# A change to a kernel

A Trainium2 kernel in raw Bass. Each change is traced through the code before it is run; then its result is given, and at the end why.

## The inputs

From the reference program:

~~~python
kernel_name = 'mk_macaron_d1_jaxref_r8_eb19ef'
_drawn_inputs = setup_inputs
def setup_inputs(seed: int=0):
    np.random.seed(seed)
    _w = jnp.asarray
    def _L0_attn_setup():
        import jax, jax.numpy as jnp
        import numpy as np
        B, T, C, H = (4, 256, 128, 16)
        D = C // H
        SCALE = float(np.sqrt(C / H))
        key = jax.random.key(seed)
        ks = jax.random.split(key, 6)
        s = 0.02
        return {'X': jax.random.normal(ks[0], (B, T, C), dtype=jnp.float32), 'Wq': jax.random.normal(ks[1], (C, C), dtype=jnp.float32) * s, 'Wk': jax.random.normal(ks[2], (C, C), dtype=jnp.float32) * s, 'Wv': jax.random.normal(ks[3], (C, C), dtype=jnp.float32) * s, 'Wo': jax.random.normal(ks[4], (C, C), dtype=jnp.float32) * s, 'bo': jax.random.normal(ks[5], (C,), dtype=jnp.float32) * s}
    _L0_attn_in = _L0_attn_setup()
    def _L0_ffn_setup():
        import jax, jax.numpy as jnp
        import numpy as np
        BLOCK = 16
        _GRID = jnp.array([0.0, 0.5, 1.0, 1.5, 2.0, 3.0, 4.0, 6.0], dtype=jnp.float32)
        _MID = jnp.array([0.25, 0.75, 1.25, 1.75, 2.5, 3.5, 5.0], dtype=jnp.float32)
        def fp4_quant_dequant(x):
            shape = x.shape
            xb = x.reshape(shape[:-1] + (shape[-1] // BLOCK, BLOCK))
            scale = jnp.max(jnp.abs(xb), axis=-1, keepdims=True) / 6.0
            scale = jnp.maximum(scale, jnp.float32(1e-12))
            xn = xb / scale
            idx = jnp.searchsorted(_MID, jnp.abs(xn))
            q = _GRID[idx] * jnp.sign(xn) * scale
            return q.reshape(shape)
        def fp4_linear(x, w):
            xq = fp4_quant_dequant(x)
            wq = fp4_quant_dequant(w)
            return jnp.einsum('bsk,nk->bsn', xq, wq)
        key = jax.random.key(seed)
        k1, k2, k3, k4 = jax.random.split(key, 4)
        H, I = (128, 352)
        x = jax.random.normal(k1, (4, 512, H), dtype=jnp.float32)
        w_gate = jax.random.normal(k2, (I, H), dtype=jnp.float32) * 0.02
        w_up = jax.random.normal(k3, (I, H), dtype=jnp.float32) * 0.02
        w_down = jax.random.normal(k4, (H, I), dtype=jnp.float32) * 0.02
        return {'x': x, 'w_gate': w_gate, 'w_up': w_up, 'w_down': w_down}
    _L0_ffn_in = _L0_ffn_setup()
    _d = {'L0_attn_X': _L0_attn_in['X'], 'L0_attn_Wq': _L0_attn_in['Wq'], 'L0_attn_Wk': _L0_attn_in['Wk'], 'L0_attn_Wv': _L0_attn_in['Wv'], 'L0_attn_Wo': _L0_attn_in['Wo'], 'L0_attn_bo': _L0_attn_in['bo'], 'L0_ffn_w_gate': _L0_ffn_in['w_gate'], 'L0_ffn_w_up': _L0_ffn_in['w_up'], 'L0_ffn_w_down': _L0_ffn_in['w_down']}
    _x0 = _d['L0_attn_X']
    _d['L0_attn_X'] = jax.random.normal(jax.random.fold_in(jax.random.key(seed), 1), (16, 256, 128), dtype=_x0.dtype)
    del _x0
    return _d
def setup_inputs(seed=0):
    import zlib
    import numpy as np
    out = dict(_drawn_inputs(seed))
    spreads = {}
    factors = {'L0_attn_Wq': 8.0,
     'L0_attn_Wk': 8.0,
     'L0_attn_Wv': 7.223,
     'L0_attn_Wo': 7.073,
     'L0_ffn_w_gate': 5.66,
     'L0_ffn_w_up': 5.501,
     'L0_ffn_w_down': 5.522}
    for name, (base, spread) in spreads.items():
        noise = np.random.default_rng([zlib.crc32(name.encode()), seed]).standard_normal(out[name].shape)
        drawn = base * np.exp(spread * noise) if base else spread * noise
        out[name] = jnp.asarray(drawn.astype(out[name].dtype))
    for name, factor in factors.items():
        out[name] = (out[name] * factor).astype(out[name].dtype)
    return out
~~~

## The kernel

This version passes the check below. Parts that the changes do not touch are left out, as marked.

~~~python
from contextlib import ExitStack
import numpy as np
import concourse.bass as bass
from concourse import mybir
F32 = mybir.dt.float32
BF16 = mybir.dt.bfloat16
I16 = mybir.dt.int16
ALU = mybir.AluOpType
ACT = mybir.ActivationFunctionType
AX_X = mybir.AxisListType.X
P = 128
T = 256
NT = T // P
H = 16
D = 8
BLOCK = 16
# ... lines 17 to 30 left out
SCALE_MIN = 1e-12
# ... lines 32 to 34 left out
QSTEPS = 8
QEXPS = 6
NORMED = 4
FFN_LAG = {step: lag for lag, steps in enumerate((
    "lnS",
    "lnV lnN",
    "xq xr",
    "xT gu0 h0 gu1 h1",
    "hq hr",
    "",
# ... lines 45 to 52 stand in the diff
HALF_STEPS = 9
ATT_LAG = {step: lag for lag, steps in enumerate((
    "lnS lnA lnE",
    "lnN bias xT xTc qk c1 split c2",
    "third stack v",
    "",
    "S0 S1 S2 S3 S4 S5 S6 S7 S8 S9 S10 S11",
    "nmS nm ST0 ST1 ST2 ST3 ST4",
    "ST5 ST6 ST7 ST8 ST9 ST10 ST11 AV0 AV1 AV2 AV3 oc0 oc1",
    "oT0 oT1 n0 n1 yT yTc wo wa sS sA sE",
)) for step in steps.split()}
ATT_ORDER = """
nmS ST5 S0 oT0 third  ST6 lnN n0 S1  ST7 nm S2 stack  ST8 S3 AV0 AV1 bias
ST9 oc0 oT1 xT n1 S4  ST10 xTc lnS S5  ST11 lnA S6 yT  ST0 yTc lnE S7 qk wo
ST1 c1 wa S8  ST2 split S9 AV2 AV3  ST3 c2 oc1 sS S10 v  ST4 sA S11 sE
""".split()
# ... lines 69 to 74 left out
FFN_TURN = " ".join(f"f.{step}" for step in FFN_ORDER)
WARM = """
f.hT0 f.xT lnN f.hT1 f.xq f.gu0 xT xTc f.lnV f.gu1 qk c1 third f.hq f.h0 f.h1 lnS lnA split lnE f.xr f.lnS f.dn0 f.hr f.lnN f.dn1 v c2 stack
"""
FIRST_SCORES = """
third f.hT0 f.xT lnN f.hT1 f.xq f.gu0 xT xTc f.gu1 qk c1 f.dn0 f.dn1 f.hq f.h0 f.h1 split f.hr f.xr v c2 stack
"""
FIRST_REST = "f.hT0 f.hT1 f.dn0 f.dn1 f.hq f.hr"
REST_TRANSPOSES = "f.hT0 f.hT1 f.dn0 f.dn1"
REST_SCORES = "S0 S1 S2 lnS S3 f.hT0 S4 lnA S5 f.hT1 S6 lnE S7 f.dn0 S8 f.dn1 S9 S10 S11"
FULL = " ".join(ATT_ORDER)
FFN_TO_ATT = [(13, None, FFN_TURN), (14, 0, WARM), (15, 1, WARM), (16, 2, WARM), (17, 3, WARM), (18, 4, FIRST_SCORES),
# ... lines 87 to 102 stand in the diff
WOVEN_THIRDS = 3
# ... lines 104 to 110 stand in the diff
AV_BANK = "ot0"
SERIES = {k: (k, 0, 1) for k in ("xT", "qk", "v", "nm", "yT", "wo")}
SERIES.update({f"oT{j}": ("oT", j, NT) for j in range(NT)})
SERIES.update({f"S{c}": ("S", c, CHUNKS) for c in range(CHUNKS)})
SERIES.update({f"ST{c}": ("ST", c, CHUNKS) for c in range(CHUNKS)})
SERIES.update({f"AV{g}": ("AV", g, GROUPS) for g in range(GROUPS)})
def count(step, b):
    name, n, length = SERIES[step]
    return name, length * b + n + 1
def bank_user_before(step, it, batches):
    at = ATT_ORDER.index(step)
    users = [s for s in ATT_ORDER if ATT_BANK.get(s) == ATT_BANK[step]]
    earlier = [s for s in users if ATT_ORDER.index(s) < at][::-1]
    later = [s for s in users if ATT_ORDER.index(s) >= at][::-1]
    if not isinstance(it, int):
        s, back = (earlier[0], 0) if earlier else (later[0], 1)
        return s, it - back - ATT_LAG[s]
    for back in range(it + 1):
        for s in (earlier if back == 0 else users[::-1]):
            if 0 <= it - back - ATT_LAG[s] < batches:
                return s, it - back - ATT_LAG[s]
    return None
def first(b, n):
    return isinstance(b, int) and b < n
def in_tail(c, b):
    return isinstance(b, int) and (b, c) in TAIL
# ... lines 137 to 148 left out
def copied_by_vector(step, b):
    return isinstance(b, int) and b in VECTOR_COPIES[step]
def wait_apart(eng, semaphore, n, passed):
    eng.wait_ge(semaphore, n)
    if not isinstance(n, int):
        eng.sem_inc(passed, 1)
class Pipeline:
    def __init__(self, order, lag, unroll, batches, steps, end=None):
        self.order, self.lag, self.unroll, self.batches, self.steps = order, lag, unroll, batches, steps
        depth = max(lag.values())
# ... lines 159 to 161 left out
    def step(self, name, it, turn):
        b = it - self.lag[name]
        if name in self.steps and not (isinstance(it, int) and not 0 <= b < self.batches):
            self.steps[name](b, (turn - self.lag[name]) % self.unroll, it)
# ... lines 166 to 169 left out
        for it in its:
# ... lines 171 to 196 left out
        for it in {turn[n] for turn in turns} - {None}:
            for step, lag in pipeline.lag.items():
                assert (pipeline is ffn, it, step) in woven or not 0 <= it - lag < pipeline.batches, (it, step)
def macaron_kernel(nc, X, Wq, Wk, Wv, Wo, bo, Wg, Wu, Wd, out):
    NB, _, C = X.shape
    I = Wg.shape[0]
    KT = -(-I // P)
# ... lines 204 to 212 left out
    with ctx:
        def sb(name, shape, dt=F32, home=ctx):
            return home.enter_context(nc.sbuf_tensor(name, shape, dt))
        def sem(name):
            return ctx.enter_context(nc.semaphore(name))
# ... lines 218 to 230 left out
        class QuantBuffers:
            def __init__(self, n, m, turns, home=ctx):
                self.m, self.blocks = m, m // BLOCK
                self.amax, self.inv = (sb(f"{n}_{k}", [P, m // BLOCK], F32, home) for k in ("amax", "inv"))
# ... lines 235 to 240 left out
                self.step = sem(f"{n}_step")
                self.magic_ready = sem(f"{n}_magic_ready")
                self.ready = sem(f"{n}_ready")
        class NormBuffers:
            def __init__(self, n, turns, kept=1):
# ... lines 246 to 252 left out
                self.step = sem(f"{n}_step")
                self.rstd_ready = sem(f"{n}_rstd_ready")
                self.mean_neg_ready = sem(f"{n}_mean_neg_ready")
                self.shift_ready = sem(f"{n}_shift_ready")
                self.out_ready = sem(f"{n}_out_ready")
        wn = 3 * KT * P
        weights_only = ExitStack()
        w_raw = sb("w_raw", [P, wn], home=weights_only)
        wn_gu = 2 * KT * P
        wquant = QuantBuffers("w", wn_gu, 1, weights_only)
        dquant = QuantBuffers("wd", wn - wn_gu, 1, weights_only)
# ... lines 264 to 266 left out
        fln = NormBuffers("fln", 2)
        f_sum, f_squares, f_unused = sb("f_sum", [P, NT]), sb("f_squares", [P, NT]), sb("f_unused", [P, 2 * NT, C], BF16)
        xquant = QuantBuffers("xq", NT * C, 2)
        hquant = QuantBuffers("hq", NT * I, 2)
# ... lines 271 to 275 left out
        gln = NormBuffers("gln", 0, NB)
# ... lines 277 to 288 left out
        yT = sb("yT", [P, T])
# ... lines 290 to 297 left out
        def ffn_pipeline(base, steps):
            if base:
                return Pipeline(FFN2_ORDER, FFN2_LAG, FFN_UNROLL, NB, steps)
            return Pipeline(FFN_ORDER, FFN_LAG, FFN_UNROLL, NB, steps, FFN1_END)
        class FfnBanks:
            def __init__(self, gate, up, xT, hT, dn):
                self.gate, self.up, self.xT, self.hT, self.dn = gate, up, xT, hT, dn
        ffn1_ps = FfnBanks(gate=(s0, s2), up=(s1, st0), xT=st1, hT=at0, dn=ot0)
        ffn2_ps = FfnBanks(gate=(s0, at1), up=(s1, s2), xT=at1, hT=st0, dn=st1)
        X_CHUNKS = [(0, 2), (2, 6), (6, NB)]
        x_loaded = [sem(f"x_loaded{i}") for i in range(len(X_CHUNKS))]
        w_cleared, w_loaded, wd_loaded, wa_loaded, bias_loaded = (
            sem("w_cleared"), sem("w_loaded"), sem("wd_loaded"), sem("wa_loaded"), sem("bias_loaded"))
        v_cleared = sem("v_cleared")
# ... lines 312 to 317 stand in the diff
        silu_ready = [sem(f"gu{j}_silu_ready") for j in range(NT)]
        h_ready = [sem(f"gu{j}_h_ready") for j in range(NT)]
        hT_filled = [sem(f"hT{j}_filled") for j in range(NT)]
        hT_read = [sem(f"hT{j}_read") for j in range(NT)]
        dn_filled, x_ready = sem("dn_filled"), sem("x_ready")
        series = sorted({name for name, _, _ in SERIES.values()})
        filled = {k: sem(f"{k}_filled") for k in series}
        taken = {k: sem(f"{k}_taken") for k in series}
        parts1_ready, parts2_ready, parts3_ready = (
            sem("parts1_ready"), sem("parts2_ready"), sem("parts3_ready"))
        parts_stored, stacks_loaded, bias_added = sem("parts_stored"), sem("stacks_loaded"), sem("bias_added")
        nm_step, nm_loaded, masked, inv_ready = sem("nm_step"), sem("nm_loaded"), sem("masked"), sem("inv_ready")
        stored = sem("stored")
        last_step, last_ready, last_filled, last_x = sem("last_step"), sem("last_ready"), sem("last_filled"), sem("last_x")
        LAST = NB - 1
# ... lines 333 to 338 stand in the diff
        passed_sp, passed_pool, passed_dve, passed_pe = sem("passed_sp"), sem("passed_pool"), sem("passed_dve"), sem("passed_pe")
        CONSTS = 8
        block = ctx.enter_context(nc.Block())
        @block.sync
        def _(sp):
            def load_x(n):
                lo, hi = X_CHUNKS[n]
                sp.dma_start(x_all[:, lo:hi], x_dram[:, lo:hi]).then_inc(x_loaded[n], 16)
            load_x(0)
            raw = w_raw[:, :].rearrange("p (t c) -> p t c", c=P)
# ... lines 349 to 352 left out
            sp.dma_start(w_raw[:, wn_gu:wn_gu + I], Wd).then_inc(wd_loaded, 16)
# ... lines 354 to 356 left out
            for j in range(NT):
                sp.dma_start(bias2[:, j, :], bo.rearrange("(o c) -> o c", o=1).to_broadcast([P, C])).then_inc(bias_loaded, 16)
            words = v_stack_words.shape[2]
            sp.wait_ge(consts, 7)
            sp.dma_start(v_stack_words, zeros_bf[:, 0:HG, :].rearrange("p h k -> p (h k)").unsqueeze(1)
                         .to_broadcast([P, v_stack_words.shape[1], words])).then_inc(v_cleared, 16)
            sp.wait_ge(ones_ready, 1)
            sp.dma_start(k_stack[QROWS:SROWS, :, :, :].rearrange("p s h t -> p (s h) t"),
                         ones[:, :].unsqueeze(1).to_broadcast([PARTS, ATT_UNROLL * H, T])).then_inc(ones_stacked, 16)
            for stack, rows, ready, steps in ((q_stack, mask_q, mask_q_ready, MASK_RUN + 1), (k_stack, mask_k, mask_k_ready, MASK_RUN + 2)):
                sp.wait_ge(ready, steps)
                sp.dma_start(stack[SROWS:ROWS, :, :, :].rearrange("p s h t -> p (s h) t"),
                             rows[:, :].unsqueeze(1).to_broadcast([MASK_ROWS, ATT_UNROLL * H, T])).then_inc(masks_stacked, 16)
            def stack(b, s, it):
# ... lines 371 to 384 left out
                sp.dma_start(q_stack[QROWS:SROWS, s].rearrange("p h t -> p (h t)").rearrange("p (n w) -> p n w", w=width),
                             zeros_bf[0:PARTS].rearrange("p h k -> p (h k)").unsqueeze(1)
                             .to_broadcast([PARTS, H * T // width, width])).then_inc(stacks_loaded, 16)
# ... lines 388 to 392 left out
            att = Pipeline(ATT_ORDER, ATT_LAG, ATT_UNROLL, NB, {"stack": stack, "nm": load_nm})
# ... lines 394 to 396 left out
            with sp.Fori(0, LAST, 1) as b:
                wait_apart(sp, x_ready, b + NB + 1, passed_sp)
# ... lines 399 to 404 left out
        def _(pool):
# ... lines 406 to 416 left out
            def inverse_std(ln, n):
                pool.wait_ge(ln.step, LNSTEPS * (n + 1))
                nc.gpsimd.tensor_tensor(ln.mean_neg[:, :], ln.mv[:, :, 0], minus_one[:, :], ALU.mult).then_inc(ln.mean_neg_ready, 1)
                at = n
                if ln.kept == 1:
                    at = 0
                    if not first(n, 1):
                        pool.wait_ge(ln.out_ready, NT * n)
                nc.gpsimd.tensor_tensor(ln.rstd[:, at, :], ln.var_eps[:, :], half_power[:, :], ALU.pow).then_inc(ln.rstd_ready, 1)
                pool.wait_ge(ln.rstd_ready, n + 1)
                pool.wait_ge(ln.mean_neg_ready, n + 1)
                nc.gpsimd.tensor_tensor(ln.shift[:, at, :], ln.mean_neg[:, :], ln.rstd[:, at, :], ALU.mult).then_inc(ln.shift_ready, 1)
            def rescale(q, n, s):
                pool.wait_ge(q.step, QSTEPS * (n + 1))
# ... lines 431 to 443 stand in the diff
                    if not first(b, 1):
                        wait_apart(pool, f_squares_ready, NT * b, passed_pool)
                        wait_apart(pool, fln.shift_ready, b, passed_pool)
                    nc.gpsimd.tensor_scalar(fln.mean_neg[:, :], f_sum[:, :], -1.0 / C, None, ALU.mult).then_inc(fln.mean_neg_ready, 1)
                def x_inverse_std(b, s, it):
                    wait_apart(pool, f_squares_ready, NT * (b + 1), passed_pool)
                    nc.gpsimd.tensor_scalar(fln.var_eps[:, :], f_squares[:, :], 1.0 / C, EPS, ALU.mult, ALU.add).then_inc(f_var_ready, 1)
                    pool.wait_ge(f_var_ready, b + 1)
                    if not first(b, 1):
                        pool.wait_ge(fln.out_ready, NT * b)
                    nc.gpsimd.tensor_tensor(fln.rstd[:, 0, :], fln.var_eps[:, :], half_power[:, :], ALU.pow).then_inc(fln.rstd_ready, 1)
                    pool.wait_ge(fln.rstd_ready, b + 1)
                    nc.gpsimd.tensor_tensor(fln.shift[:, 0, :], fln.mean_neg[:, :], fln.rstd[:, 0, :], ALU.mult).then_inc(fln.shift_ready, 1)
                def x_rescale(b, s, it):
                    if base or not first(b, 2):
                        pool.wait_ge(f_xT_filled, b + base - 1)
                    rescale(xquant, b + base, s)
                def h_rescale(b, s, it):
                    if base or not first(b, 2):
# ... lines 463 to 473 stand in the diff
                pool.wait_ge(parts2_ready, b + 1)
                if first(b, WOVEN_THIRDS):
                    pool.wait_ge(hquant.step, QSTEPS * (b + BEHIND_EXPS) + QEXPS)
                nc.gpsimd.tensor_tensor(qk_parts[:, s % PART_TURNS, 2, :], qk_rest[:, :], qk_parts[:, s % PART_TURNS, 1, :],
                                        ALU.subtract).then_inc(parts3_ready, 1)
            def bias(b, s, it):
                pool.wait_ge(aln.out_ready, NT * (b + 1))
# ... lines 481 to 490 left out
            ffn1, ffn2 = ffn(0, ffn1_ps), ffn(NB, ffn2_ps)
# ... lines 492 to 514 left out
            pool_steps = {"lnE": lambda b, s, it: inverse_std(aln, b), "sE": lambda b, s, it: inverse_std(gln, b), "third": third_parts, "bias": bias}
            pool_steps.update({f"ST{c}": mask(c) for c in range(CHUNKS)})
            all_phases(pool, ffn1, Pipeline(ATT_ORDER, ATT_LAG, ATT_UNROLL, NB, pool_steps), ffn2, {}, 4)
        @block.scalar
        def _(act):
            def norm_apply(ln, by, turn, n, b, out_used):
# ... lines 521 to 524 left out
                for j in range(NT):
                    nc.scalar.activation(ln.out[:, turn, C * j:C * j + C], x_all[:, b, j, :], ACT.Identity,
                                         scale=by.rstd[:, at, j:j + 1], bias=by.shift[:, at, j:j + 1]).then_inc(ln.out_ready, 1)
            def magic(q, n):
                act.wait_ge(q.step, QSTEPS * n + QEXPS)
                nc.scalar.activation(q.magic[:, :], q.exps[:, :], ACT.Copy, scale=MAGIC_MUL, bias=MAGIC_ADD).then_inc(q.magic_ready, 1)
            def ffn(base, ps):
                def magic_weights(b, s, it):
                    if not base and first(b, 1):
                        magic(wquant, 0)
                    elif not base and first(b, 2):
                        magic(dquant, 0)
                def h_magic(b, s, it):
                    if not alone(b):
                        magic(xquant, b + base + ALONE)
                        magic(hquant, b + base)
                def x_sums(b, s, it):
# ... lines 542 to 545 left out
                    if not first(b, 1):
                        wait_apart(act, fln.mean_neg_ready, b, passed_act)
                    for j in range(NT):
                        nc.scalar.activation(f_unused[:, j, :], x_all[:, b, j, :], ACT.Copy, accum_out=f_sum[:, j:j + 1]).then_inc(f_sum_ready, 1)
                def x_squares(b, s, it):
                    wait_apart(act, fln.mean_neg_ready, b + 1, passed_act)
# ... lines 552 to 561 left out
                def x_copy(b, s, it):
# ... lines 563 to 567 left out
                    nc.scalar.copy(f_xT[:, s, :], ps.xT[:, 0:T]).then_inc(f_xT_read, 1)
                def gate_silu(j):
                    def f(b, s, it):
                        act.wait_ge(gu_filled[j], b + base + 1)
                        if base or not first(b, 1):
                            act.wait_ge(h_ready[j], b + base)
# ... lines 574 to 598 left out
            def a_x_copy(b, s, it):
                ps, done = wait_filled("xT", b)
# ... lines 601 to 624 left out
            def exp(c):
                g = c // 3
                def f(b, s, it):
# ... lines 628 to 632 left out
                    nc.scalar.activation(probs[:, c, :], ps[:, :], ACT.Exp, scale=SCALE).then_inc(done, 1)
# ... lines 634 to 643 left out
            def y_copy(b, s, it):
                if copied_by_vector("yTc", b):
                    return
                ps, done = wait_filled("yT", b)
                if not first(b, 1):
                    act.wait_ge(filled["wo"], b)
                nc.scalar.copy(yT[:, :], ps[:, 0:T]).then_inc(done, 1)
            ffn1, ffn2 = ffn(0, ffn1_ps), ffn(NB, ffn2_ps)
# ... lines 652 to 661 left out
            steps = {"lnN": a_norm, "xTc": a_x_copy, "c1": first_parts, "c2": second_parts, "v": v_copy, "nm": nm_copy, "yTc": y_copy}
            steps.update({f"ST{c}": exp(c) for c in range(CHUNKS)})
            steps.update({f"oc{pair}": o_copy(pair) for pair in range(PAIRS)})
            def last_copy(j):
                def f():
                    act.wait_ge(last_filled, j + 1)
                    nc.scalar.copy(x_all[:, LAST, j, :], last_dn[j][:, 0:C]).then_inc(last_x, 1)
                return f
            last = {f"hT{j}": lambda j=j: ffn2.steps[f"hT{j}"](LAST, LAST % FFN_UNROLL, ffn2.stop - 1) for j in range(NT)}
            last.update({f"dn{j}": last_copy(j) for j in range(NT)})
            all_phases(act, ffn1, Pipeline(ATT_ORDER, ATT_LAG, ATT_UNROLL, NB, steps), ffn2, last, 5)
        @block.vector
        def _(dve):
# ... lines 675 to 705 stand in the diff
            def round_fp4(*jobs, magic_here=()):
                for q, s, n in jobs:
                    if q in magic_here:
                        dve.wait_ge(q.step, QSTEPS * n + QEXPS)
                        nc.vector.tensor_scalar(q.magic[:, :], q.exps[:, :], MAGIC_MUL, MAGIC_ADD, ALU.mult, ALU.add).then_inc(q.magic_ready, 1)
                for q, s, n in jobs:
                    dve.wait_ge(q.magic_ready, n + 1)
                    nc.vector.tensor_tensor(q.sum[:, :], q.odd[:, :], q.magic[:, :], ALU.add).then_inc(q.step, 1)
                for q, s, n in jobs:
                    dve.wait_ge(q.step, QSTEPS * n + QEXPS + 1)
# ... lines 716 to 721 left out
                if not first(n, 1):
                    wait_apart(dve, ln.shift_ready, n, passed_dve)
                for j in range(NT):
                    nc.vector.bn_aggr(ln.mv[:, j, :], ln.stats[:, j, :]).then_inc(ln.step, 1)
            def norm_variance(ln, n):
                dve.wait_ge(ln.step, LNSTEPS * n + 2 * NT)
                nc.vector.tensor_scalar(ln.var_eps[:, :], ln.mv[:, :, 1], EPS, None, ALU.add).then_inc(ln.step, 1)
# ... lines 729 to 739 stand in the diff
                nc.vector.tensor_tensor(q.out[:, 0, :].rearrange("p (n k) -> p n k", k=BLOCK),
                                        q.grid[:, 0, :].rearrange("p (n k) -> p n k", k=BLOCK),
                                        q.scale[:, 0, :].unsqueeze(2).to_broadcast([P, q.blocks, BLOCK]), ALU.mult).then_inc(q.ready, 1)
            def quantise_half(j, s):
                q, n, done = hquant, hquant.blocks // NT, HALF_STEPS * j
                cols, blk = slice(I * j, I * j + I), slice(n * j, n * j + n)
                def blocks(t):
                    return t.rearrange("p (n k) -> p n k", k=BLOCK)
                dve.wait_ge(h_ready[j], 2 * NB)
                nc.vector.tensor_reduce(q.amax[:, blk], blocks(f_h[:, j, :]), AX_X, ALU.max, apply_absolute_value=True).then_inc(last_step, 1)
                dve.wait_ge(last_step, done + 1)
                if j == 0:
                    dve.wait_ge(q.ready, 2 * NB - 2)
                nc.vector.tensor_scalar(q.scale[:, s, blk], q.amax[:, blk], 1.0 / 6.0, SCALE_MIN, ALU.mult, ALU.max).then_inc(last_step, 1)
                dve.wait_ge(last_step, done + 2)
                nc.vector.reciprocal(q.inv[:, blk], q.scale[:, s, blk]).then_inc(last_step, 1)
                dve.wait_ge(last_step, done + 3)
                nc.vector.scalar_tensor_tensor(out=blocks(q.normed[:, cols]), in0=blocks(f_h[:, j, :]), scalar=BELOW_ONE,
                                               in1=q.inv[:, blk].unsqueeze(2).to_broadcast([P, n, BLOCK]),
                                               op0=ALU.mult, op1=ALU.mult).then_inc(last_step, 1)
                dve.wait_ge(last_step, done + 4)
                upper = q.normed[:, cols].bitcast(I16).rearrange("p (n two) -> p n two", two=2)[:, :, 1]
                nc.vector.tensor_scalar(q.odd[:, cols].bitcast(I16), upper, 1, None, ALU.bitwise_or).then_inc(last_step, 1)
                dve.wait_ge(last_step, done + 5)
                nc.vector.tensor_scalar(q.exps[:, cols].bitcast(I16), q.odd[:, cols].bitcast(I16), EXP_BITS, None,
                                        ALU.bitwise_and).then_inc(last_step, 1)
                dve.wait_ge(last_step, done + 6)
                nc.vector.tensor_scalar(q.magic[:, cols], q.exps[:, cols], MAGIC_MUL, MAGIC_ADD, ALU.mult, ALU.add).then_inc(last_step, 1)
                dve.wait_ge(last_step, done + 7)
                nc.vector.tensor_tensor(q.sum[:, cols], q.odd[:, cols], q.magic[:, cols], ALU.add).then_inc(last_step, 1)
                dve.wait_ge(last_step, done + 8)
# ... lines 771 to 784 stand in the diff
                        quantise_gate_up(x_job(b, s))
                    elif not base and first(b, 2):
                        quantise_down(x_job(b, s))
                    elif first(b, ahead):
                        quantise(x_job(b, s))
                def round_x(b, s, it):
                    if not base and first(b, 1):
                        round_weights(wquant, (xquant, s, b))
                    elif not base and first(b, 2):
                        round_weights(dquant, (xquant, s, b))
                    elif first(b, ahead):
                        round_fp4((xquant, s, b + base), magic_here=(xquant,))
                def quantise_both(b, s, it):
                    if halved(base, b):
                        for j in range(NT):
                            quantise_half(j, s)
# ... lines 801 to 807 stand in the diff
                    if alone(b):
                        round_fp4((hquant, s, b + base), magic_here=(hquant,))
                    else:
                        round_fp4((xquant, (s + ahead) % FFN_UNROLL, b + base + ahead), (hquant, s, b + base))
                def gate_up(j):
                    def f(b, s, it):
                        n = b + base
                        dve.wait_ge(silu_ready[j], n + 1)
                        if base or not first(b, 1):
                            dve.wait_ge(hquant.step, QSTEPS * (n - 1) + NORMED)
                        nc.vector.tensor_tensor(f_h[:, j, :], f_silu[:, j, :], ps.up[j][:, 0:I], ALU.mult).then_inc(h_ready[j], 1)
                    return f
                def x_copy(b, s, it):
                    if base and copied_by_vector("f.xT", b):
# ... lines 822 to 829 stand in the diff
                dve.wait_ge(filled[k], n)
                return att_ps[ATT_BANK[step]], taken[k]
            def a_stats(b, s, it):
                dve.wait_ge(x_ready, b + 1)
                norm_stats(aln, b, b)
            def rest(b, s, it):
                dve.wait_ge(parts1_ready, b + 1)
# ... lines 837 to 840 left out
            def row_max(c):
                def f(b, s, it):
# ... lines 843 to 845 left out
                    j, h0, n = (0, 4 * c, 4) if c < 4 else (1, 2 * (c - 4), 2)
                    nc.vector.tensor_reduce(nm[:, j, h0:h0 + n], ps[:, :].rearrange("p (h k) -> p h k", h=n), AX_X,
# ... lines 848 to 860 left out
            def normalise(j):
                def f(b, s, it):
                    ps, done = wait_filled(f"oT{j}", b)
                    v = ps[:, 0:H * SLOT].rearrange("p (h w) -> p h w", w=SLOT)
                    if not first(b, 1):
                        dve.wait_ge(filled["yT"], b)
                    nc.vector.reciprocal(row_inv[:, j, :], v[:, :, D]).then_inc(inv_ready, 1)
                    dve.wait_ge(inv_ready, NT * b + j + 1)
                    nc.vector.tensor_tensor(y[:, j, :].rearrange("p (h d) -> p h d", d=D), v[:, :, 0:D],
                                            row_inv[:, j, :].unsqueeze(2).to_broadcast([P, H, D]), ALU.mult).then_inc(done, 1)
                return f
            def wo_add(b, s, it):
                ps, done = wait_filled("wo", b)
# ... lines 874 to 883 left out
            def y_copy(b, s, it):
                if copied_by_vector("yTc", b):
                    ps, done = wait_filled("yT", b)
                    dve.wait_ge(filled["wo"], b)
                    nc.vector.tensor_copy(yT[:, :], ps[:, 0:T]).then_inc(done, 1)
            def out_stats(b, s, it):
                wait_apart(dve, taken["wo"], b + 1, passed_dve)
                norm_stats(gln, b, b)
            ffn1, ffn2 = ffn(0, ffn1_ps), ffn(NB, ffn2_ps)
            steps = {"sS": out_stats, "sA": lambda b, s, it: norm_aggregate(gln, b),
                     "sE": lambda b, s, it: norm_variance(gln, b), "lnS": a_stats, "lnA": lambda b, s, it: norm_aggregate(aln, b),
                     "lnE": lambda b, s, it: norm_variance(aln, b), "split": rest, "nmS": split_max, "wa": wo_add, "yTc": y_copy}
            steps.update({f"S{c}": row_max(c) for c in range(CHUNKS)})
            steps.update({f"n{j}": normalise(j) for j in range(NT)})
            steps.update({f"oc{pair}": o_copy(pair) for pair in range(PAIRS)})
            all_phases(dve, ffn1, Pipeline(ATT_ORDER, ATT_LAG, ATT_UNROLL, NB, steps), ffn2, {})
        @block.tensor
        def _(pe):
            pe.wait_ge(consts, 7)
            pe.wait_ge(wquant.ready, 1)
            wt = wquant.out[:, 0, :].rearrange("p (t c) -> p t c", c=P)
# ... lines 905 to 910 left out
            def transpose_down():
                pe.wait_ge(dquant.ready, 1)
                wd = dquant.out[:, 0, :].rearrange("p (t c) -> p t c", c=P)
# ... lines 914 to 918 left out
            def ffn(base, ps):
                def x_transpose(b, s, it):
                    n = b + base
                    if base:
                        if first(b, 1):
                            pe.wait_ge(taken["nm"], NB)
                        pe.wait_ge(silu_ready[1], n)
                    pe.wait_ge(xquant.ready, n + 1)
                    if base or not first(b, 1):
                        pe.wait_ge(f_xT_read, n)
                    for j in range(NT):
                        last = nc.tensor.transpose(ps.xT[:, P * j:P * j + P], xquant.out[:, s, C * j:C * j + C], ident[:, :])
                    last.then_inc(f_xT_filled, 1)
                def gate_up(j):
                    def f(b, s, it):
# ... lines 934 to 938 left out
                        if base or not first(b, 1):
                            pe.wait_ge(h_ready[j], n)
                        x = f_xT[:, s, P * j:P * j + P]
                        nc.tensor.matmul(ps.gate[j][:, 0:I], x, wguT[:, 0, :], start=True, stop=True)
                        nc.tensor.matmul(ps.up[j][:, 0:I], x, wguT[:, 1, :], start=True, stop=True).then_inc(gu_filled[j], 1)
                    return f
                def h_transpose(j):
                    def f(b, s, it):
                        n = b + base
                        if base and first(b, 1):
# ... lines 949 to 954 stand in the diff
                            pe.wait_ge(hT_read[0], 2 * (n + 1))
                        elif base or not first(b, 1):
                            pe.wait_ge(hT_read[1], 2 * n)
                        for t in range(KT):
                            k = P if t < KT - 1 else KLAST
                            last = nc.tensor.transpose(ps.hT[0:k, P * t:P * t + P],
                                                       hquant.out[:, s, I * j + P * t:I * j + P * t + k], ident[:, :])
# ... lines 962 to 969 left out
                def down_last(j):
                    def f():
                        pe.wait_ge(x_ready, 2 * NB - 1)
                        down_half(last_dn[j][:, 0:C], LAST, 2 * NB - 1, j).then_inc(last_filled, 1)
                    return f
                def down(j):
                    def f(b, s, it):
                        n = b + base
                        if j == 0:
                            if base or not first(b, 1):
                                pe.wait_ge(x_ready, n)
                            if base and first(b, 1):
                                pe.wait_ge(taken["ST"], CHUNKS * NB)
# ... lines 983 to 986 left out
                steps = {"xT": x_transpose}
                for j in range(NT):
                    steps.update({f"gu{j}": gate_up(j), f"hT{j}": h_transpose(j), f"dn{j}": down(j)})
                last = {f"dn{j}": down_last(j) for j in range(NT)}
                last.update({f"hT{j}": lambda j=j: steps[f"hT{j}"](LAST, LAST % FFN_UNROLL, None) for j in range(NT)})
                return ffn_pipeline(base, steps), last
            def bank_for(step, b, it):
                user = bank_user_before(step, it, NB)
# ... lines 995 to 997 left out
                elif ATT_BANK[step] == "st1":
                    pe.wait_ge(f_xT_read, NB)
                elif ATT_BANK[step] in ("s0", "s1", "s2", "st0"):
                    for ready in h_ready:
                        pe.wait_ge(ready, NB)
                elif ATT_BANK[step] == "at0":
                    pe.wait_ge(x_ready, NB)
                return att_ps[ATT_BANK[step]], filled[SERIES[step][0]]
            def a_x_transpose(b, s, it):
                ps, done = bank_for("xT", b, it)
                pe.wait_ge(aln.out_ready, NT * (b + 1))
# ... lines 1009 to 1011 left out
            def qk(b, s, it):
# ... lines 1013 to 1015 left out
                pe.wait_ge(taken["xT"], b + 1)
# ... lines 1017 to 1019 left out
            def v(b, s, it):
                ps, done = bank_for("v", b, it)
                pe.wait_ge(taken["xT"], b + 1)
# ... lines 1023 to 1025 left out
            def scores(c):
                j, h0, n = (0, 4 * c, 4) if c < 4 else (1, 2 * (c - 4), 2)
# ... lines 1028 to 1066 left out
            def attend(g):
# ... lines 1068 to 1072 left out
                def f(b, s, it):
                    ps = att_ps[AV_BANK]
                    if half == 0:
                        if g == 0 and first(b, 1):
                            pe.wait_ge(x_ready, NB)
# ... lines 1078 to 1107 left out
            def wo(b, s, it):
                ps, done = bank_for("wo", b, it)
                pe.wait_ge(taken["yT"], b + 1)
# ... lines 1111 to 1140 left out
~~~

## The check

Each version is built for the chip and then run in the instruction-level simulator with its race detector on. The run must end, and the outputs must be finite and agree with the reference within bounds. A version can fail by a data race, a semaphore race, a deadlock, NaN or inf, wrong values, a read of memory that it has not written, or a refusal by the build. The simulator fills memory that was never written with NaN and refuses most reads of bytes that still belong to an earlier tile.

## Change 1, to the kernel above

~~~diff
--- before.py
+++ after.py
@@ -45,8 +45,11 @@
     "hT0 hT1 dn0 dn1",
 )) for step in steps.split()}
 FFN_ORDER = "hT0 xT hT1 xq lnV gu0 lnS hq gu1 dn0 xr h0 hr h1 lnN dn1".split()
-FFN2_ORDER = [step for step in FFN_ORDER if step not in ("lnS", "lnV")]
-FFN2_LAG = {step: max(0, FFN_LAG[step] - 1) for step in FFN2_ORDER}
+FFN2_ORDER = "hT0 xT hT1 xq gu0 lnN hq hs gu1 dn0 xr h0 xa hr h1 dn1".split()
+FFN2_LAG = {"xa": 0, "hs": FFN_LAG["hr"]}
+FFN2_LAG.update({step: max(0, lag - 1) for step, lag in FFN_LAG.items() if step not in ("lnS", "lnV")})
+AMAX_AHEAD = 5
+WHOLE_BEFORE = 2
 FFN_UNROLL = 2
 ALONE = FFN_LAG["hq"] - FFN_LAG["xq"]
 LAST_ORDER = "hT0 dn0 hT1 dn1".split()
@@ -87,16 +90,16 @@
               (19, None, FIRST_REST), (20, None, REST_TRANSPOSES), (21, 4, REST_SCORES), (None, 1, "bias"), (None, 2, "bias"),
               (None, 3, "bias"), (None, 4, "bias"), (None, 5, FULL), (None, 6, FULL), (None, 7, FULL)]
 LAST_PROBS = "nmS ST5 oT0 n0  ST6 nm f.xq  ST7 oT1  ST8  ST9 n1  ST10  ST11 AV0 yT f.xr"
-LAST_RESIDUAL = "f.lnN  ST0  ST1 AV1 oc0 yTc  ST2 AV2  ST3  ST4 AV3 wo f.xq oc1 wa sS sA sE"
+LAST_RESIDUAL = "f.lnN f.xa  ST0  ST1 AV1 oc0 yTc  ST2 AV2  ST3  ST4 AV3 wo f.xq oc1 wa sS sA sE"
 LAST_VALUES = """
 ST5  ST6 f.xT  ST7 oT0 n0  ST8  ST9 AV0  ST10  ST11 f.xr f.gu0 AV1 f.gu1 oT1 n1 oc0 yT yTc AV2 AV3 f.h0 wo f.h1 wa oc1
 """
-SECOND_GATES = "f.xT f.xq f.gu0 oT0 f.gu1 f.hq n0 f.xr f.h0 f.h1 f.hr f.lnN"
-THIRD_GATES = "f.xT f.xq f.gu0 oT1 f.gu1 f.hq n1"
-THIRD_PRODUCTS = "f.xr f.h0 f.h1 f.hr f.lnN yT"
-FOURTH_GATES = "f.hT0 f.xT f.hT1 f.xq f.gu0 yTc f.gu1 wo f.dn0 f.hq wa"
-FOURTH_PRODUCTS = "f.xr f.h0 sS f.h1 sA sE f.hr f.lnN f.dn1"
-ATT_TO_FFN = [(0, 16, FULL.replace("ST4", "f.lnN ST4")), (1, 17, FULL.replace("ST4", "f.lnN ST4")), (None, 18, FULL), (None, 19, FULL),
+SECOND_GATES = "f.xT f.xq f.gu0 oT0 f.gu1 f.hq n0 f.xr f.h0 f.h1 f.hr f.lnN f.xa"
+THIRD_GATES = "f.hs f.xT f.xq f.gu0 oT1 f.gu1 f.hq n1"
+THIRD_PRODUCTS = "f.xr f.h0 f.h1 f.hr f.lnN f.xa yT"
+FOURTH_GATES = "f.hs f.hT0 f.xT f.hT1 f.xq f.gu0 yTc f.gu1 wo f.dn0 f.hq wa"
+FOURTH_PRODUCTS = "f.xr f.h0 sS f.h1 sA sE f.lnN f.xa f.hr f.dn1"
+ATT_TO_FFN = [(0, 16, FULL.replace("ST4", "f.lnN f.xa ST4")), (1, 17, FULL.replace("ST4", "f.lnN f.xa ST4")), (None, 18, FULL), (None, 19, FULL),
               (1, 20, LAST_PROBS), (2, 20, LAST_RESIDUAL), (2, 21, LAST_VALUES), (3, 22, SECOND_GATES),
               (4, 22, THIRD_GATES), (None, 21, "sS sA sE"), (4, 22, THIRD_PRODUCTS), (5, 22, FOURTH_GATES), (5, 22, FOURTH_PRODUCTS)]
 VECTOR_COPIES = {"oc0": (14, 15), "oc1": (14,), "yTc": (13, 14), "f.xT": (0,)}
@@ -104,7 +107,7 @@
 BEHIND_EXPS = 12
 TAIL = [(14, c) for c in range(5, CHUNKS)] + [(15, c) for c in range(CHUNKS)]
 TAIL_BANKS = "st1 st0 s0 s1 s2 st1 st0 s0 s1 s2 st1 st0 s2 st1 st0 s2 st1 st0 st1".split()
-assert sorted(FFN_ORDER) == sorted(FFN_LAG) and sorted(ATT_ORDER) == sorted(ATT_LAG)
+assert sorted(FFN_ORDER) == sorted(FFN_LAG) and sorted(FFN2_ORDER) == sorted(FFN2_LAG) and sorted(ATT_ORDER) == sorted(ATT_LAG)
 ATT_BANK = {"oT0": "at0", "oT1": "at0", "yT": "at0", "wo": "at0", "nm": "at1", "xT": "at1", "qk": "at1", "v": "at1"}
 ATT_BANK.update({f"S{c}": f"s{c % 3}" for c in range(CHUNKS)})
 ATT_BANK.update({f"ST{c}": f"st{c % 2}" for c in range(CHUNKS)})
@@ -312,6 +315,7 @@
         wqk_ready, consts, ones_ready, ones_stacked = sem("wqk_ready"), sem("consts"), sem("ones_ready"), sem("ones_stacked")
         mask_q_ready, mask_k_ready, masks_stacked = sem("mask_q_ready"), sem("mask_k_ready"), sem("masks_stacked")
         wT_filled, wT_read = sem("wT_filled"), sem("wT_read")
+        h_half_ready, x_amax_ready = sem("h_half_ready"), sem("x_amax_ready")
         f_sum_ready, f_squares_ready, f_var_ready = sem("f_sum_ready"), sem("f_squares_ready"), sem("f_var_ready")
         f_xT_filled, f_xT_read = sem("f_xT_filled"), sem("f_xT_read")
         gu_filled = [sem(f"gu{j}_filled") for j in range(NT)]
@@ -333,6 +337,8 @@
         last_dn = (st1, ot0)
         def halved(base, b):
             return base and isinstance(b, int) and b == LAST
+        def whole(base, b):
+            return not base or (isinstance(b, int) and b < WHOLE_BEFORE)
         def alone(b):
             return isinstance(b, int) and b + ALONE >= NB
         passed_act = sem("passed_act")
@@ -431,13 +437,12 @@
                 nc.gpsimd.tensor_tensor(
                     q.out[:, s, :].rearrange("p (n k) -> p n k", k=BLOCK), q.grid[:, s, :].rearrange("p (n k) -> p n k", k=BLOCK),
                     q.scale[:, s, :].unsqueeze(2).to_broadcast([P, q.blocks, BLOCK]), ALU.mult).then_inc(q.ready, 1)
-            def rescale_half(j, s):
-                pool.wait_ge(last_step, HALF_STEPS * (j + 1))
+            def rescale_half(j, s, ready):
                 n = hquant.blocks // NT
                 nc.gpsimd.tensor_tensor(
                     hquant.out[:, s, I * j:I * j + I].rearrange("p (n k) -> p n k", k=BLOCK),
                     hquant.grid[:, s, I * j:I * j + I].rearrange("p (n k) -> p n k", k=BLOCK),
-                    hquant.scale[:, s, n * j:n * j + n].unsqueeze(2).to_broadcast([P, n, BLOCK]), ALU.mult).then_inc(last_ready, 1)
+                    hquant.scale[:, s, n * j:n * j + n].unsqueeze(2).to_broadcast([P, n, BLOCK]), ALU.mult).then_inc(ready, 1)
             def ffn(base, ps):
                 def x_mean(b, s, it):
                     wait_apart(pool, f_sum_ready, NT * (b + 1), passed_pool)
@@ -463,11 +468,23 @@
                         pool.wait_ge(hT_filled[NT - 1], b + base - 1)
                     if halved(base, b):
                         for j in range(NT):
-                            rescale_half(j, s)
+                            pool.wait_ge(last_step, HALF_STEPS * (j + 1))
+                            rescale_half(j, s, last_ready)
+                    elif whole(base, b):
+                        rescale(hquant, b + base, s)
                     else:
-                        rescale(hquant, b + base, s)
+                        pool.wait_ge(hquant.step, QSTEPS * (b + base + 1))
+                        rescale_half(0, s, h_half_ready)
+                def h_rescale_rest(b, s, it):
+                    if halved(base, b) or whole(base, b):
+                        return
+                    if not (isinstance(b, int) and b >= NB - 2):
+                        pool.wait_ge(hquant.step, QSTEPS * (b + base + 1) + QEXPS)
+                    rescale_half(1, s, hquant.ready)
                 steps = {"xr": x_rescale, "hr": h_rescale}
-                if not base:
+                if base:
+                    steps["hs"] = h_rescale_rest
+                else:
                     steps.update({"lnS": x_mean, "lnV": x_inverse_std})
                 return ffn_pipeline(base, steps)
             def third_parts(b, s, it):
@@ -675,31 +692,38 @@
             for n in range(2):
                 nc.vector.memset(w_raw[KLAST:P, (KT * n + KT - 1) * P:(KT * n + KT) * P], 0.0).then_inc(w_cleared, 1)
             nc.vector.memset(w_raw[:, wn_gu + I:wn], 0.0).then_inc(w_cleared, 1)
-            def quantise(*jobs):
+            def quantise(*jobs, x_with_amax=None):
                 def wait(q, n, k):
                     dve.wait_ge(q.step, QSTEPS * n + k)
                 def blocks(q, src):
                     return src.rearrange("p (n k) -> p n k", k=BLOCK)
-                for q, s, n, src, released in jobs:
-                    nc.vector.tensor_reduce(q.amax[:, :], blocks(q, src), AX_X, ALU.max, apply_absolute_value=True).then_inc(q.step, 1)
-                for q, s, n, src, released in jobs:
-                    wait(q, n, 1)
+                for q, s, n, src, released, ready in jobs:
+                    if q is not x_with_amax:
+                        for source in ready:
+                            dve.wait_ge(*source)
+                        nc.vector.tensor_reduce(q.amax[:, :], blocks(q, src), AX_X, ALU.max, apply_absolute_value=True).then_inc(q.step, 1)
+                for q, s, n, src, released, ready in jobs:
+                    if q is x_with_amax:
+                        dve.wait_ge(x_amax_ready, n - NB - AMAX_AHEAD + 1)
+                    else:
+                        wait(q, n, 1)
                     if released:
                         dve.wait_ge(*released)
-                    nc.vector.tensor_scalar(q.scale[:, s, :], q.amax[:, :], 1.0 / 6.0, SCALE_MIN, ALU.mult, ALU.max).then_inc(q.step, 1)
-                for q, s, n, src, released in jobs:
+                    nc.vector.tensor_scalar(q.scale[:, s, :], q.amax[:, :], 1.0 / 6.0, SCALE_MIN, ALU.mult,
+                                            ALU.max).then_inc(q.step, 2 if q is x_with_amax else 1)
+                for q, s, n, src, released, ready in jobs:
                     wait(q, n, 2)
                     nc.vector.reciprocal(q.inv[:, :], q.scale[:, s, :]).then_inc(q.step, 1)
-                for q, s, n, src, released in jobs:
+                for q, s, n, src, released, ready in jobs:
                     wait(q, n, 3)
                     nc.vector.scalar_tensor_tensor(out=blocks(q, q.normed[:, :]), in0=blocks(q, src), scalar=BELOW_ONE,
                                                    in1=q.inv[:, :].unsqueeze(2).to_broadcast([P, q.blocks, BLOCK]),
                                                    op0=ALU.mult, op1=ALU.mult).then_inc(q.step, 1)
-                for q, s, n, src, released in jobs:
+                for q, s, n, src, released, ready in jobs:
                     wait(q, n, 4)
                     upper = q.normed[:, :].bitcast(I16).rearrange("p (n two) -> p n two", two=2)[:, :, 1]
                     nc.vector.tensor_scalar(q.odd[:, :].bitcast(I16), upper, 1, None, ALU.bitwise_or).then_inc(q.step, 1)
-                for q, s, n, src, released in jobs:
+                for q, s, n, src, released, ready in jobs:
                     wait(q, n, 5)
                     nc.vector.tensor_scalar(q.exps[:, :].bitcast(I16), q.odd[:, :].bitcast(I16), EXP_BITS, None,
                                             ALU.bitwise_and).then_inc(q.step, 1)
@@ -729,11 +753,11 @@
             def quantise_gate_up(x_job):
                 dve.wait_ge(w_loaded, 16 * 4)
                 dve.wait_ge(w_cleared, 2)
-                quantise(x_job, (wquant, 0, 0, w_raw[:, 0:wn_gu], None))
+                quantise(x_job, (wquant, 0, 0, w_raw[:, 0:wn_gu], None, ()))
             def quantise_down(x_job):
                 dve.wait_ge(wd_loaded, 16)
                 dve.wait_ge(w_cleared, 3)
-                quantise(x_job, (dquant, 0, 0, w_raw[:, wn_gu:wn], None))
+                quantise(x_job, (dquant, 0, 0, w_raw[:, wn_gu:wn], None, ()))
             def round_weights(q, x_job):
                 round_fp4(x_job, (q, 0, 0), magic_here=(xquant,))
                 dve.wait_ge(q.step, QSTEPS)
@@ -771,14 +795,12 @@
                 nc.vector.tensor_tensor(q.grid[:, s, cols], q.sum[:, cols], q.magic[:, cols], ALU.subtract).then_inc(last_step, 1)
             def ffn(base, ps):
                 def x_job(b, s):
-                    dve.wait_ge(fln.out_ready, NT * (b + base + 1))
                     return (xquant, s, b + base, fln.out[:, s, :],
-                            (xquant.ready, b + base - 1) if base or not first(b, 2) else None)
+                            (xquant.ready, b + base - 1) if base or not first(b, 2) else None, ((fln.out_ready, NT * (b + base + 1)),))
                 def h_job(b, s):
-                    for j in range(NT):
-                        dve.wait_ge(h_ready[j], b + base + 1)
                     return (hquant, s, b + base, f_h[:, :, :].rearrange("p j i -> p (j i)"),
-                            (hquant.ready, b + base - 1) if base or not first(b, 2) else None)
+                            (hquant.ready, b + base - 1) if base or not first(b, 2) else None,
+                            [(ready, b + base + 1) for ready in h_ready])
                 ahead = ALONE
                 def quantise_x(b, s, it):
                     if not base and first(b, 1):
@@ -801,7 +823,8 @@
                     elif alone(b):
                         quantise(h_job(b, s))
                     else:
-                        quantise(x_job(b + ahead, (s + ahead) % FFN_UNROLL), h_job(b, s))
+                        quantise(x_job(b + ahead, (s + ahead) % FFN_UNROLL), h_job(b, s),
+                                 x_with_amax=xquant if base and not first(b, AMAX_AHEAD - ahead) else None)
                 def round_both(b, s, it):
                     if halved(base, b):
                         return
@@ -822,8 +845,16 @@
                         dve.wait_ge(f_xT_filled, b + base + 1)
                         dve.wait_ge(gu_filled[NT - 1], b + base - 1)
                         nc.vector.tensor_copy(f_xT[:, s, :], ps.xT[:, 0:T]).then_inc(f_xT_read, 1)
+                def x_amax(b, s, it):
+                    if first(b, AMAX_AHEAD):
+                        return
+                    dve.wait_ge(fln.out_ready, NT * (b + base + 1))
+                    nc.vector.tensor_reduce(xquant.amax[:, :], fln.out[:, s, :].rearrange("p (n k) -> p n k", k=BLOCK), AX_X, ALU.max,
+                                            apply_absolute_value=True).then_inc(x_amax_ready, 1)
                 steps = {"xq": quantise_x, "xr": round_x, "hq": quantise_both, "hr": round_both, "xT": x_copy}
                 steps.update({f"h{j}": gate_up(j) for j in range(NT)})
+                if base:
+                    steps["xa"] = x_amax
                 return ffn_pipeline(base, steps)
             def wait_filled(step, b):
                 k, n = count(step, b)
@@ -949,6 +980,8 @@
                             pe.wait_ge(taken["ST"], CHUNKS * NB)
                         if halved(base, b):
                             pe.wait_ge(last_ready, j + 1)
+                        elif j == 0 and not whole(base, b):
+                            pe.wait_ge(h_half_ready, n + 1 - NB - WHOLE_BEFORE)
                         else:
                             pe.wait_ge(hquant.ready, n + 1)
                         if j:
~~~

### Trace

1. The diff, in order.
 - `FFN2_ORDER` is written out. `lnN` moves up, and `hs` and `xa` are new. `FFN2_LAG` gives lnN 0, xa 0, xq/xr 1, xT/gu/h 2, hq/hr 3, hs 4, hT/dn 5. `AMAX_AHEAD = 5`, `WHOLE_BEFORE = 2`.
 - The woven strings gain `f.xa` and `f.hs`; in `FOURTH_PRODUCTS`, lnN moves before hr.
 - The assert covers the FFN2 step lists.
 - New semaphores are `h_half_ready` and `x_amax_ready`; the new helper is `whole`.
 - Pool: `rescale_half` takes a semaphore, `h_rescale` does half 0 for later batches, and `h_rescale_rest` does half 1.
 - Vector: `quantise` takes ready lists and can skip the x amax; `x_amax` is new.
 - Tensor: the `h_transpose` wait for half 0 changes.

2. Are all steps present in the woven turns? `xa` has lag 0 and is needed for ffn turns 0 to 5. It stands in both `FULL.replace` strings, `LAST_RESIDUAL`, `SECOND_GATES`, `THIRD_PRODUCTS` and `FOURTH_PRODUCTS`. `hs` has lag 4 and is needed at 4 and 5; `THIRD_GATES` and `FOURTH_GATES` have it. The assertion on woven steps is met.

3. Does the amax exist before the scale reads it? `x_amax` for batch m runs at turn m, after hq. The x job for m comes from hq with b = m-2 at turn m+1. `x_amax` skips b < 5, and hq uses the flag for b >= 3, so x batch 5 is the first. Its wait is 21-16-5+1 = 1, which the first `x_amax` increment meets. For the last, m = 15: wait 11, and there are 11 increments (5 to 15). The counts agree.

4. Is `xquant.amax` overwritten too early? At turn m the scale of x m-1 reads it, and the Vector queue then waits for step 2, which the scale increments, before reciprocal. `x_amax` follows, so the read has completed. The scale increments by 2 and the total per batch stays 8, so `QEXPS`, `NORMED` and `QSTEPS` waits keep their meaning.

5. Was a wait on `fln.out_ready` lost? With the flag the list is skipped, but `x_amax` waited for `NT * (b + base + 1)` on the same engine for that batch, and its completion is waited for. For unflagged jobs the waits sit before each reduce. Weight jobs pass `()` and keep their load waits. Nothing is lost.

6. Is there a cycle from the moved lnN? Scalar lnN at turn m writes the fln.out slot of batch m-2, normalised in hq of turn m-1. Its exact wait is among the omitted lines, but that earlier batch needs nothing from the present turn. `x_amax` waits for lnN, and the rounding in hr comes after it. No cycle appears in the printed lines.

7. Pool `hs` at turn t handles b = t-4 and waits for `QSTEPS * (b + base + 1) + QEXPS`, the exps of batch t-3, made by hq of turn t. That hq needs `hquant.ready` >= b_h+base-1, which is batch t-5, finished by hs at t-1. For b = 13 the wait is 8*30+6 = 246, batch 14's exps in the unhalved quantise at turn 17. For b = 14 the wait is skipped, since batch 15 counts on `last_step`. Pool had already waited for batch 14's full step in hr. No deadlock. The slot release is sound too: hr for the same b waited for `hT_filled[NT - 1]`, and scale/grid are released by `hquant.ready`. `quantise_half` waits for 30, reached by b = 13.

8. Now the Tensor wait for half 0: `elif j == 0 and not whole(base, b): pe.wait_ge(h_half_ready, n + 1 - NB - WHOLE_BEFORE)`. By hand: b = 2 gives 1, and the first Pool half increment is batch 2. b = 14 gives 13, and batches 2 to 14 make 13. b = 15 uses `last_ready`. b = 0 as an integer uses `hquant.ready`. The counts are right wherever `whole` answers truly.

9. Does `whole` answer truly for b = 1? It returns true only if `isinstance(b, int) and b < WHOLE_BEFORE`; a loop value is never whole. Pool handles batch 1 at turn 4 (hr) and turn 5 (hs), both woven with integers, so it runs `rescale(hquant, ...)`, which increments only `hquant.ready`. Tensor handles batch 1 at lag 5, turn 6, after the last woven turn, 5.

10. Is turn 6 inside the hardware loop? The loop bounds are in the omitted Pipeline lines. Printed evidence: the woven turns end at attention 7 (depth 7) and ffn2 5 (depth 5), and ffn1 is woven again from 13 (depth 6). Loops from depth+1 cover 8..15, 6..15 and 7..12, the two ffn ones each an even number of turns for an unroll of 2. `AMAX_AHEAD = 5` fits too: the first loop hq would be b = 3, whose x batch is 5. So turn 6 most likely has a symbolic b.

11. With symbolic b equal to 1, `not whole` holds and the wait is 1+16+1-16-2 = 0. It passes at once. Before the change this path waited for `hquant.ready` >= 18. hT0 of batch 1 then reads `hquant.out[:, 1, 0:I]`, which Pool's whole rescale wrote.

12. Does anything else order that read? At turn 5, Tensor xT waits for `xquant.ready` 20, from Pool xr at turn 4, which `THIRD_PRODUCTS` puts before hr. hT1 of batch 0 waits for `hquant.ready` 17, one short. gu waits for `h_ready` of batch 2 and for the f_xT copy, neither through Pool's hr. Vector hq at turn 5 waits for `hquant.ready` >= 17 as well; the wait for 18 is in hq of turn 6, after this transpose is issued. Pool's later xr gives `xquant.ready` 21, which Tensor waits for only in xT of turn 6, after hT0 in `FFN2_ORDER`. hT1 of batch 1 waits for 18, but comes after hT0. The Trainium skill's overview says that engines run in parallel and synchronise only through semaphores, so no printed line closes this pair.

13. Weighing: the amax hand-over, step counts, `hs` chain and slot releases close. What stays open is the Tensor read of batch 1's first half against the Pool write, with a threshold of 0. In time Pool probably finishes first, so values may well be right, but a race detector would report an unordered pair. The doubt is whether the omitted code unrolls turn 6 with integers; then the version would pass. The forecast is a data race on `hquant.out`.

Verdict before the run: it fails with a data race (chance of passing: 36 in 100).

### Result

The version failed with a data race.

~~~text
RaceCondition: Single-core race (core 0)
READ(hq_out) without proper synchronization with prior op WRITE(hq_out) which is Pool instruction #450, but this READ is only synchronized with Pool instructions through #449.
Prior Instruction I-1399 :  PL TensorTensor wait:S[hq_step]>=144 out=[dt.float32@hq_out_set+704:[[1408, 128], [1, 704]]] in=[dt.bfloat16@hq_grid_set+704:[[1408, 128], [1, 704]], dt.float32@hq_scale_set+44:[[88, 128], [1, 44], [0, 16]]] op=AluOpType.mult  update:S[hq_ready]++1
Current Instruction I-8230 :  PE Matmult wait:S[hT1_read]>=R[PE_tmp_8227] out=[dt.float32@bank3_set:[[512, 128], [1, 128]]] in=[dt.float32@ident_set:[[128, 128], [1, 128]], dt.float32@hq_out_set+704:[[1408, 128], [1, 128]]] start_tensor_calc=True stop_tensor_calc=True is_transpose=True tile_size=(128, 128) tile_position=(0, 0) 
~~~

## Trying a fix

Steps 9 to 12 found this. Pool #450, waiting for `hq_step` 144, is batch 1's whole write; PE's register-waited read of `hq_out` +704 is its `hT0`, with half threshold 0. `WHOLE_BEFORE` must equal the first loop batch, 1, giving Pool a half increment to match.

~~~diff
--- before.py
+++ after.py
@@ -50,5 +50,5 @@
 FFN2_LAG.update({step: max(0, lag - 1) for step, lag in FFN_LAG.items() if step not in ("lnS", "lnV")})
 AMAX_AHEAD = 5
-WHOLE_BEFORE = 2
+WHOLE_BEFORE = 1
 FFN_UNROLL = 2
 ALONE = FFN_LAG["hq"] - FFN_LAG["xq"]
~~~

Batch 1 now raises `h_half_ready` in turn 4, and its `hT0` waits for 1; batch 14 waits for 14 of 14. The new `hs` work in turn 5 waits for `hquant.step` 150, which batch 2's `hq` reaches needing only `hquant.ready` 17, already given by batch 0. Then `hs` raises it to 18. No cycle shows; a second fault hidden behind this race in the later turns is the main risk. Chance of passing: 83 in 100.

The patched version passed the check.

The run confirms that batch 1's first half is now ordered by a real count; the patched version was not run on a chip. The patch cures the fault. It gives up only batch 1's whole rescale: its second half now waits for batch 2's exps.

Two wordings are too strong. "`WHOLE_BEFORE` must equal" 1: it must not exceed 1. "needing only `hquant.ready` 17": that `hq` also waits for `h_ready`, `fln.out_ready` and `xquant.ready`.

## Why change 1 failed

Unless another chain of waits orders the pair, a hand-over needs both engines to choose the same semaphore for one batch and the consumer's threshold to count the producer's write. `whole` tests `isinstance(b, int)`, so its answer depends on where an engine meets the batch. Before the change `hquant.ready` served every batch that was not halved, whether woven or looped.

The Trainium skill's overview says that engines synchronise only through semaphores and that unsynchronised access is a real hazard. A chip thus has no guarantee either, though neither version was run on one.

The trace in hindsight. Steps 9 to 12 decided it, and the message names that same pair. The values in steps 11 and 12 hold on recount. Step 9 leaves out `not base`: with base 0 `whole` is true for a loop value too, so its sentence holds only for the second feed-forward. In step 12, "after this transpose is issued" is only the order of the list: no printed wait holds Vector's `hq` of turn 6 until then, but `hT0` waits for nothing from it.

Step 10 inferred from printed lines, since the Pipeline's loop bounds are left out, that turn 6 is in the loop. The register-valued wait on the read settles that. The remark in step 13 that Pool "probably finishes first" was a guess, and the result does not settle it. No second fault showed: the patched version keeps the amax hand-over and the split rescale, and it passed.

To carry over. When a branch whose answer depends on where an engine meets a batch, such as one on `isinstance(b, int)`, selects which semaphore carries a hand-over, evaluate it for the same batch on the producing and the consuming engine, whose lags may put one in woven turns and the other in the loop. Compute the wait's value at the first loop trip; a threshold of 0 orders nothing.
